# A change to a kernel

A Trainium2 kernel in Tile for eight cores. Each change is traced through the code before it is run; then its result is given, and at the end why.

## The inputs

From the reference program:

~~~python
kernel_name = 'mk_macaron_d2_jaxref_r8_6435d7'
~~~

The reference program's inputs, by name, type and shape, before any split over the cores:

~~~text
L0_attn_x: bfloat16 [8, 256, 128]
L0_attn_Wq: bfloat16 [4, 128, 128]
L0_attn_bq: bfloat16 [4, 128]
L0_attn_Wk: bfloat16 [4, 128, 128]
L0_attn_bk: bfloat16 [4, 128]
L0_attn_Wv: bfloat16 [4, 128, 128]
L0_attn_bv: bfloat16 [4, 128]
L0_attn_Wo: bfloat16 [4, 128, 128]
L0_attn_bo: bfloat16 [4, 128]
L0_attn_ln1_s: bfloat16 [4, 128]
L0_attn_ln1_b: bfloat16 [4, 128]
L0_attn_W1: bfloat16 [4, 128, 512]
L0_attn_b1: bfloat16 [4, 512]
L0_attn_W2: bfloat16 [4, 512, 128]
L0_attn_b2: bfloat16 [4, 128]
L0_attn_ln2_s: bfloat16 [4, 128]
L0_attn_ln2_b: bfloat16 [4, 128]
L0_ffn_router_w: bfloat16 [8, 128]
L0_ffn_experts_bias: bfloat16 [8]
L0_ffn_w1: bfloat16 [8, 128, 256]
L0_ffn_w3: bfloat16 [8, 128, 256]
L0_ffn_w2: bfloat16 [8, 256, 128]
L0_ffn_sw1: bfloat16 [1, 128, 256]
L0_ffn_sw3: bfloat16 [1, 128, 256]
L0_ffn_sw2: bfloat16 [1, 256, 128]
L1_attn_W_attn: bfloat16 [128, 384]
L1_attn_b_attn: bfloat16 [384]
L1_attn_W_proj: bfloat16 [128, 128]
L1_attn_b_proj: bfloat16 [128]
L1_ffn_gate_w: bfloat16 [8, 128]
L1_ffn_w1: bfloat16 [8, 128, 512]
L1_ffn_w2: bfloat16 [8, 512, 128]
~~~

## The kernel

This version passes the check below. Parts that the changes do not touch are left out, as marked.

~~~python
import ml_dtypes
import numpy as np
import concourse.bass as bass
import concourse.tile as tile
from concourse import mybir
from concourse.kernels.custom_comms.mesh import tile_mesh_allgather_device
F32 = mybir.dt.float32
F16 = mybir.dt.float16
BF = mybir.dt.bfloat16
ACT = mybir.ActivationFunctionType
OP = mybir.AluOpType
AX = mybir.AxisListType
ET = mybir.EngineType
def input_shard_spec():
    return {"L0_attn_x": (("core_a", "core_b", "hbm"), None, None)}
class K:
    def __init__(self, tc, ins, outs):
        self.tc, self.nc, self.ins, self.outs = tc, tc.nc, ins, outs
        self.n = 0
        self.nst = {1e-5: 0, 1e-6: 0}
        self.pre = {}
    def w(self, shape, dt, tag, bufs=None):
        self.n += 1
        return self.work.tile(shape, dt, tag=tag, name=f"{tag}_{self.n}", bufs=bufs)
    def p(self, shape, dt, tag):
        self.n += 1
        return self.psum.tile(shape, dt, tag="bank", name=f"{tag}_{self.n}")
    def c(self, shape, dt, name):
        return self.const.tile(shape, dt, name=name)
    def inl(self, arr, dt, name, eng=None):
        arr = np.ascontiguousarray(arr)
        t = self.c(list(arr.shape), dt, name)
        src = self.nc.inline_tensor(arr)
        (eng or self.nc.sync).dma_start(out=t[:], in_=src[:])
        return t
# ... lines 36 to 63 left out
        nc, ins = self.nc, self.ins
# ... lines 65 to 67 left out
        W1, W3, W2 = {}, {}, {}
        def ld(e0, n, names, engs):
            t1 = self.c([128, n, 256], BF, f"mw1_{e0}")
            t3 = self.c([128, n, 256], BF, f"mw3_{e0}")
            t2 = self.c([128, n, 2, 128], BF, f"mw2_{e0}")
            a, b, c = names
            s = 0 if e0 == 8 else e0
            engs[0].dma_start(out=t1[:], in_=ins[a][s:s + n].rearrange("e d h -> d e h"))
            engs[1].dma_start(out=t3[:], in_=ins[b][s:s + n].rearrange("e d h -> d e h"))
            engs[2].dma_start(out=t2[:], in_=ins[c][s:s + n].rearrange("e (c p) d -> p e c d", p=128))
            for i in range(n):
                W1[e0 + i], W3[e0 + i], W2[e0 + i] = t1[:, i], t3[:, i], t2[:, i]
# ... lines 80 to 90 left out
        nc, ins = self.nc, self.ins
# ... lines 92 to 146 left out
        self.sel = self.inl(ssrc.astype(bf), BF, "sel")
# ... lines 148 to 157 left out
    def stats(self, z, eps):
        nc = self.nc
        st = self.st[eps][:, self.nst[eps]]
        self.nst[eps] += 1
        nc.vector.bn_stats(out=st[:, 0:6], in_=z)
        mv = self.w([128, 2], F32, "mv", bufs=4)
        nc.vector.bn_aggr(out=mv[:], in_=st)
        rs = self.w([128, 1], F32, "rs", bufs=4)
        self.last_pow = nc.gpsimd.tensor_tensor(out=rs[:], in0=mv[:, 1:2], in1=self.nhalf[:], op=OP.pow)
        return mv, rs
    def ln(self, z, eps, dt, tag, bufs=4):
        mv, rs = self.stats(z, eps)
        xh = self.w([128, 128], dt, tag, bufs=bufs)
        self.nc.vector.tensor_scalar(out=xh[:], in0=z, scalar1=mv[:, 0:1], scalar2=rs[:], op0=OP.subtract, op1=OP.mult)
        return xh
    def lnT(self, x, eps, precise):
        nc = self.nc
        hi = self.w([128, 256], F16, "xhi")
        lo = self.w([128, 256], BF, "xlo") if precise else None
        sts = [self.pre.pop(c) if c in self.pre else self.bn(x[c], eps) for c in range(2)]
        mr = [self.agg(sts[c]) for c in range(2)]
        pts = []
        for c in range(2):
            xh = self.w([128, 128], F32 if precise else F16, "xhf" if precise else "xhh", bufs=4)
            nc.vector.tensor_scalar(out=xh[:], in0=x[c], scalar1=mr[c][0][:, 0:1], scalar2=mr[c][1][:], op0=OP.subtract, op1=OP.mult)
            pt = self.p([128, 128], F32 if precise else F16, "sm")
            nc.tensor.transpose(out=pt[:], in_=xh[:], identity=(self.idf if precise else self.idh)[:])
            pts.append(pt)
        for c in range(2):
            s = slice(c * 128, (c + 1) * 128)
            if precise:
                nc.scalar.copy(out=hi[:, s], in_=pts[c][:])
            elif c == 1:
                nc.vector.tensor_copy(out=hi[:, s], in_=pts[c][:])
            else:
                nc.scalar.copy(out=hi[:, s], in_=pts[c][:])
        if precise:
            for c in range(2):
                s = slice(c * 128, (c + 1) * 128)
                nc.vector.tensor_tensor(out=lo[:, s], in0=pts[c][:], in1=hi[:, s], op=OP.subtract)
        return [hi, lo] if precise else [hi]
    def mmg(self, out, pairs):
        for i, (l, r) in enumerate(pairs):
            self.nc.tensor.matmul(out, lhsT=l, rhs=r, start=(i == 0), stop=(i == len(pairs) - 1))
    def rowsT(self, src, n, tag, f32=False):
        nc = self.nc
        pt = self.p([128, n], BF, "sm")
        nc.tensor.transpose(out=pt[:], in_=src[:], identity=self.idb[0:n, 0:n])
        t = self.c([128, n], BF, tag)
        nc.vector.tensor_copy(out=t[:], in_=pt[:])
        if not f32:
            return t
        t2 = self.c([128, n], F32, tag + "f")
        nc.vector.tensor_copy(out=t2[:], in_=pt[:])
        return t, t2
    def router(self, xs):
        nc = self.nc
        pl = self.p([128, 2, 8], F32, "sm")
        for c in range(2):
            s = slice(c * 128, (c + 1) * 128)
            self.mmg(pl[:, c], [(self.ones[:, 0:128], self.ebias[:])] + [(t[:, s], self.rwT[:]) for t in xs])
        lg = self.w([128, 2, 8], F32, "lg")
        nc.vector.tensor_copy(out=lg[:], in_=pl[:])
# ... lines 221 to 223 left out
        df = self.w([128, 2, 1], F32, "df")
        nc.vector.tensor_tensor(out=df[:], in0=m8[:, :, 0:1], in1=m8[:, :, 1:2], op=OP.subtract)
        th = self.w([128, 2, 1], F32, "th")
        nc.scalar.activation(out=th[:], in_=df[:], func=ACT.Tanh, scale=0.5)
        cw = self.w([128, 9, 2], F32, "cw")
        nc.gpsimd.memset(cw[:, 8], 0.5)
        return lg, m8, th, cw
    def router2(self, r, v=None):
# ... lines 232 to 238 left out
        for c in range(2):
            c1 = self.w([128, 8], F32, "c1")
            v.tensor_scalar(out=c1[:], in0=lg[:, c], scalar1=m8[:, c, 0:1], scalar2=wa[:, c], op0=OP.is_ge, op1=OP.mult)
            c2 = self.w([128, 8], F32, "c2")
            v.tensor_scalar(out=c2[:], in0=lg[:, c], scalar1=m8[:, c, 1:2], scalar2=wb[:, c], op0=OP.is_ge, op1=OP.mult)
            v.tensor_tensor(out=cw[:, 0:8, c], in0=c1[:], in1=c2[:], op=OP.add)
        return cw
    def moe_precise(self, x):
        nc = self.nc
        xs = self.lnT(x, 1e-5, True)
        self.rwT = self.rowsT(self.rw, 8, "rwT")
        self.load_late()
        W1, W3, W2 = self.mw
        acc = list(x)
        seq = [8] + list(range(8))
        cw, hs_ = None, {}
        with self.tc.manual_schedule(engines={ET.PE, ET.DVE}):
            for n in range(11):
                if n < 9:
                    e = seq[n]
                    pg = self.p([128, 2, 256], F32, "big")
                    pu = self.p([128, 2, 256], F32, "big")
                    for pp, W in ((pg, W1), (pu, W3)):
                        for hc in range(2):
                            hs = slice(hc * 128, (hc + 1) * 128)
                            self.mmg(pp[:, hc], [(W[e][:, hs], t[:]) for t in xs])
                    sg = self.w([128, 2, 256], F32, "sg", bufs=3)
                    h32 = self.w([128, 2, 256], F32, "h32", bufs=4)
# ... lines 267 to 271 left out
                    for hv in ([slice(0, 2)] if n < 8 else [slice(0, 1), slice(1, 2)]):
                        self.last_act = nc.scalar.copy(out=hh[:, hv], in_=h32[:, hv])
                    if 1 <= n <= 7:
                        nc.gpsimd.tensor_tensor(out=hl[:], in0=h32[:], in1=hh[:], op=OP.subtract)
                    hs_[n] = (hh, hl)
                if n == 0:
                    rt, h0 = self.router(xs), (hl, h32, hh)
                if n == 1:
                    nc.vector.tensor_tensor(out=h0[0][:], in0=h0[1][:], in1=h0[2][:], op=OP.subtract)
                    cw = self.router2(rt)
                if n >= 2:
                    m = n - 2
                    e = seq[m]
                    po = self.p([128, 2, 128], F32, "sm")
                    for c in range(2):
                        s = slice(c * 128, (c + 1) * 128)
                        self.mmg(po[:, c], [(t[:, hc, s], W2[e][:, hc]) for t in hs_[m] for hc in range(2)])
                    for c in range(2):
                        na = self.w([128, 128], F32, f"acc{c}", bufs=3)
# ... lines 291 to 293 left out
                if n == 8:
                    for hv in (0, 1):
                        nc.vector.tensor_tensor(out=hl[:, hv], in0=h32[:, hv], in1=hh[:, hv], op=OP.subtract)
        return acc
    def moe_fast(self, x):
        nc = self.nc
        W1, W3, W2 = self.mw
        pacc = None
        seq = [8, 7, 0, 1, 2, 3, 4, 5, 6]
        cw, hs_, po, pd = None, {}, None, {}
        with self.tc.manual_schedule(engines={ET.PE}):
            pg0 = self.p([128, 2, 256], F32, "big")
            self.warm_after(pg0[:], 16)
            xs = self.lnT(x, 1e-5, False)
            for n in range(13):
                if n < 9:
                    e = seq[n]
                    pg = pg0 if n == 0 else self.p([128, 2, 256], F32, "big")
                    pu = self.p([128, 2, 256], F32, "big")
                    for pp, W in ((pg, W1), (pu, W3)):
                        for hc in range(2):
                            hs = slice(hc * 128, (hc + 1) * 128)
                            self.mmg(pp[:, hc], [(W[e][:, hs], xs[0][:])])
                    if n == 0:
                        cw = self.router2(self.router(xs), nc.gpsimd)
                        pacc = self.p([128, 2, 128], F32, "sm")
                    sg = self.w([128, 2, 256], F16, "sgh", bufs=3)
                    self.last_act = nc.scalar.activation(out=sg[:], in_=pg[:], func=ACT.Silu)
                    hh = self.w([128, 2, 256], F16, "hh16", bufs=4)
                    nc.vector.tensor_tensor(out=hh[:], in0=sg[:], in1=pu[:], op=OP.mult)
                    hs_[n] = hh
                m = n - 2
                if 0 <= m < 9:
                    e = seq[m]
                    if m % 2 == 0:
                        po = self.p([128, 2, 2, 128], F32, "big")
                    for c in range(2):
                        s = slice(c * 128, (c + 1) * 128)
                        self.mmg(po[:, m % 2, c], [(hs_[m][:, hc, s], W2[e][:, hc]) for hc in range(2)])
                    if m % 2 == 1 or m == 8:
                        k = m // 2
                        pd[k] = self.w([128, 2, 2, 128], F16, "prod")
                        for q in range(2 if m < 8 else 1):
                            e = seq[2 * k + q]
                            if k in (1, 3):
                                for c in range(2):
# ... lines 340 to 348 left out
    def addx(self, x, pacc):
        out = []
        for c in range(2):
            t = self.w([128, 128], F32, f"acc{c}", bufs=3)
            self.nc.vector.tensor_tensor(out=t[:], in0=pacc[:, c], in1=x[c], op=OP.add)
            self.pre[c] = self.bn(t[:], 1e-5)
            out.append(t[:])
        return out
    def preload(self, func):
        with self.tc.issue_after(self.last_act.ins):
            self.nc.scalar.preload_act_table(func)
    def mm(self, o, l, r_, st=False, sp=False):
        return self.nc.tensor.matmul(o, lhsT=l, rhs=r_, start=st, stop=sp, skip_group_check=True)
    def warm_after(self, t, n):
        with self.tc.issue_after(self.last_pe.ins):
            self.warm(t, n)
    def warm(self, t, n, cols=512):
        for _ in range(n):
            self.mm(t, self.ones[:, 0:128], self.brow[:, 0, 0:cols], st=True, sp=True)
    def br(self, i, nm, j=None):
        o, n = self.boff[nm]
        if j is not None:
            o, n = o + j * 128, 128
        return self.brow[:, i, o:o + n]
    def bn(self, z, eps):
        nc = self.nc
        st = self.st[eps][:, self.nst[eps]]
        self.nst[eps] += 1
        nc.vector.bn_stats(out=st[:, 0:6], in_=z)
        return st
    def agg(self, st):
        nc = self.nc
        mv = self.w([128, 2], F32, "mv", bufs=4)
        nc.vector.bn_aggr(out=mv[:], in_=st)
        rs = self.w([128, 1], F32, "rs", bufs=4)
        self.last_pow = nc.gpsimd.tensor_tensor(out=rs[:], in0=mv[:, 1:2], in1=self.nhalf[:], op=OP.pow)
        return mv, rs
    def xhat(self, z, mr, tag="xhf"):
        xh = self.w([128, 128], F32, tag, bufs=4)
        self.nc.vector.tensor_scalar(out=xh[:], in0=z, scalar1=mr[0][:, 0:1], scalar2=mr[1][:], op0=OP.subtract, op1=OP.mult)
        return xh
    def xhat16(self, z, mr):
        xh = self.w([128, 128], F16, "xhh", bufs=4)
        self.nc.vector.tensor_scalar(out=xh[:], in0=z, scalar1=mr[0][:, 0:1], scalar2=mr[1][:], op0=OP.subtract, op1=OP.mult)
        return xh
    def tr16(self, xh):
        pt = self.p([128, 128], F16, "sm")
        self.nc.tensor.transpose(out=pt[:], in_=xh[:], identity=self.idh[:])
        return pt
    def affine3(self, z, mr, which, i, tag):
        nc = self.nc
        y0 = self.w([128, 128], F32, "y0", bufs=2)
        nc.gpsimd.tensor_scalar(out=y0[:], in0=z[:], scalar1=mr[0][:, 0:1], scalar2=mr[1][:], op0=OP.subtract, op1=OP.mult)
        return self.affine(y0, which, i, tag)
    def tr(self, xh, n=0):
        pt = self.p([128, 512], F32, "sm")
        self.warm(pt[:], n)
        self.nc.tensor.transpose(out=pt[:, 0:128], in_=xh[:], identity=self.idf[:])
        return pt[:, 0:128]
    def split_hi(self, pt, i):
        hi = self.w([128, 128], F16, "xhi1", bufs=4)
        if i is None:
            self.nc.scalar.copy(out=hi[:], in_=pt[:])
        else:
            self.nc.scalar.mul(out=hi[:], in_=pt[:], mul=self.lncf[:, 8 + i:9 + i])
        return hi
    def split_lo(self, pt, hi, i):
        lo = self.w([128, 128], BF, "xlo1", bufs=4)
        if i is None:
            self.nc.vector.tensor_tensor(out=lo[:], in0=pt[:], in1=hi[:], op=OP.subtract)
        else:
            self.nc.vector.scalar_tensor_tensor(out=lo[:], in0=pt[:], scalar=self.lncf[:, 8 + i:9 + i], in1=hi[:], op0=OP.mult, op1=OP.subtract)
        return lo
    def affine(self, xh, which, i, tag):
        nc = self.nc
        y1 = self.w([128, 128], F32, "y1", bufs=2)
        nc.gpsimd.tensor_tensor(out=y1[:], in0=xh[:], in1=self.lnb[which + "_s"][:, i], op=OP.mult)
        y2 = self.w([128, 128], F32, tag, bufs=4)
        nc.gpsimd.tensor_tensor(out=y2[:], in0=y1[:], in1=self.lnb[which + "_b"][:, i], op=OP.add)
        return y2[:]
    def qkv_bias(self, i):
        A = []
        for c in range(2):
            tk = self.p([128, 128], F32, "big")
            tq = self.p([128, 2, 128], F32, "big")
            t = (tk[:], tq[:, 0], tq[:, 1])
            for n, nm in enumerate(("k", "q", "v")):
                self.mm(t[n], self.br(i, "b" + nm), self.ones[:, 0:128], st=(n < 2))
                if i:
                    self.mm(t[n], self.aw["W" + nm][:, i], self.lncb[:, 11 + i:12 + i].broadcast_to([128, 128]))
            A.append(t)
        return A
    def qkv(self, A, i, xp, last):
        for n, nm in enumerate(("k", "q", "v")):
            self.mm(A[n], self.aw["W" + nm][:, i], xp[:], sp=last)
    def attn(self, x0):
        with self.tc.manual_schedule(engines={ET.PE, ET.Activation, ET.DVE, ET.Pool}):
# ... lines 446 to 448 left out
            mr = [self.agg(st[0])]
            st.append(self.bn(x0[1], 1e-5))
            mr.append(self.agg(st[1]))
            self.lncb, self.lncf = self.rowsT(self.lnrow, 16, "lnc", f32=True)
            A = self.qkv_bias(0)
            xh = [self.xhat(x0[0], mr[0], "xres")]
            pt = [self.tr(xh[0])]
            xh.append(self.xhat(x0[1], mr[1], "xres"))
            pt.append(self.tr(xh[1]))
            hi = [self.split_hi(pt[c], None) for c in range(2)]
            self.qkv(A[0], 0, hi[0], False)
# ... lines 460 to 466 left out
    def attn_block(self, i, x, nxt, x0):
        nc = self.nc
        C = range(2)
        S = [slice(c * 128, (c + 1) * 128) for c in C]
# ... lines 471 to 477 left out
        def ex(c, s):
            self.last_act = nc.scalar.activation(out=ekq[c][:, s], in_=A[c][s], func=ACT.Exp, bias=self.neg1[:])
        def kst(c):
            nc.vector.scalar_tensor_tensor(out=kk[c][:], in0=ekq[c][:, 0], scalar=1.0, in1=A[c][0], op0=OP.min, op1=OP.max, accum_out=ks[:, c:c + 1])
        def kvst(c):
            t = self.w([128, 128], F32, "kvt")
            nc.vector.scalar_tensor_tensor(out=t[:], in0=kk[c][:], scalar=1.0, in1=A[c][2], op0=OP.mult, op1=OP.mult, accum_out=kv[:, c:c + 1])
        e1 = [self.w([128, 128], F32, f"e1{c}") for c in C]
        def e1t(c, v):
            v.tensor_scalar(out=e1[c][:], in0=ekq[c][:, 1], scalar1=1.0, scalar2=-1.0, op0=OP.min, op1=OP.add)
        def qst(c):
            nc.vector.scalar_tensor_tensor(out=qq[c][:], in0=e1[c][:], scalar=1.0, in1=A[c][1], op0=OP.add, op1=OP.max)
# ... lines 490 to 501 left out
        self.preload(ACT.Gelu_apprx_tanh)
        e1t(0, nc.gpsimd)
        kst(0)
        kvst(0)
# ... lines 506 to 509 left out
        kg = self.w([128, 1], F32, "kg")
        nc.gpsimd.tensor_scalar(out=kg[:], in0=ks[:, 0:1], scalar1=ks[:, 1:2], scalar2=1e-30, op0=OP.add, op1=OP.max)
        rk2 = self.w([128, 1], F32, "rk2")
        nc.gpsimd.tensor_tensor(out=rk2[:], in0=kg[:], in1=self.neg1[:], op=OP.pow)
        qst(0)
        kvst(1)
        den = [self.w([128, 128], F32, f"den{c}") for c in C]
        npsi = [self.w([128, 128], F16, f"npsi{c}") for c in C]
        nc.vector.tensor_scalar(out=den[0][:], in0=qq[0][:], scalar1=nks6[:], scalar2=-1.0, op0=OP.mult, op1=OP.add)
        qst(1)
        kvs = self.w([128, 1], F32, "kvs")
        nc.gpsimd.tensor_tensor(out=kvs[:], in0=kv[:, 0:1], in1=kv[:, 1:2], op=OP.add)
        cc = self.w([128, 1], F32, "cvec")
        nc.gpsimd.tensor_tensor(out=cc[:], in0=kvs[:], in1=rk2[:], op=OP.mult)
        chl = self.w([128, 2], BF, "chl")
        nc.gpsimd.tensor_copy(out=chl[:, 0:1], in_=cc[:])
        nc.gpsimd.tensor_tensor(out=chl[:, 1:2], in0=cc[:], in1=chl[:, 0:1], op=OP.subtract)
        with nc.allow_low_precision(reason="correction factor enters the matmul in f16"):
            nc.vector.reciprocal(out=npsi[0][:], in_=den[0][:])
        nc.scalar.activation(out=den[1][:], in_=qq[1][:], func=ACT.Identity, scale=nks6[:], bias=self.neg1[:])
        wo = self.aw["Wo"][:, i]
        wof = self.w([128, 128], F16, "wof")
        nc.scalar.mul(out=wof[:], in_=wo, mul=cc[:])
        with nc.allow_low_precision(reason="correction factor enters the matmul in f16"):
            nc.vector.reciprocal(out=npsi[1][:], in_=den[1][:])
        for c in C:
# ... lines 536 to 538 left out
        for c in C:
            for f in range(4):
                self.mm(ph[c][f // 2][:, f % 2], self.br(i, "b1", f), self.ones[:, 0:128], st=(f % 2 == 0))
        self.warm(pf[1][:], 3)
        for c in C:
            self.mm(pf[c][:, 0:128], self.ones[:, 0:128], self.br(i, "b2"), st=True)
        def gg(c):
            a1 = self.w([128, 128], F32, "a1")
            nc.scalar.activation(out=a1[:], in_=pa[c][:], func=ACT.Gelu_apprx_tanh)
            a2 = self.w([128, 128], F32, "a2")
            nc.scalar.activation(out=a2[:], in_=a1[:], func=ACT.Gelu_apprx_tanh)
            return a2
        def zz(a, r):
            z = self.w([128, 128], F32, "z", bufs=4)
            nc.vector.tensor_tensor(out=z[:], in0=a[:], in1=r, op=OP.add)
            return z
# ... lines 555 to 558 left out
        z1 = zz(a1_, x[1])
        m0 = self.agg(s0)
        s1 = self.bn(z1[:], 1e-6)
        m1 = self.agg(s1)
        xh0 = self.xhat16(z0[:], m0)
        p0 = self.tr16(xh0)
        nhi = [self.w([128, 128], F16, f"nhi{c}") for c in C]
        xh1 = self.xhat16(z1[:], m1)
        p1 = self.tr16(xh1)
        nc.vector.tensor_scalar(out=nhi[0][:], in0=p0[:], scalar1=self.lncf[:, i:i + 1], scalar2=self.lncf[:, 4 + i:5 + i], op0=OP.mult, op1=OP.add)
        nc.vector.tensor_scalar(out=nhi[1][:], in0=p1[:], scalar1=self.lncf[:, i:i + 1], scalar2=self.lncf[:, 4 + i:5 + i], op0=OP.mult, op1=OP.add)
        t1 = self.w([128, 128], F32, "y1d")
        nc.vector.scalar_tensor_tensor(out=t1[:], in0=z1[:], scalar=m1[0][:, 0:1], in1=self.lnb["ln1_s"][:, i], op0=OP.subtract, op1=OP.mult)
        x11 = self.w([128, 128], F32, "y2", bufs=4)
        nc.vector.scalar_tensor_tensor(out=x11[:], in0=t1[:], scalar=m1[1][:], in1=self.lnb["ln1_b"][:, i], op0=OP.mult, op1=OP.add)
        x1 = [self.affine3(z0, m0, "ln1", i, "y2"), x11[:]]
        if i == 3:
            xb = []
            for c in C:
                t = self.w([128, 128], F32, "xb")
                nc.gpsimd.tensor_tensor(out=t[:], in0=x0[c], in1=self.lnb["ln2_b"][:, i], op=OP.add)
                xb.append(t)
        hh = []
        for c in C:
            for f in range(4):
                self.mm(ph[c][f // 2][:, f % 2], self.aw["W1"][:, i, f * 128:(f + 1) * 128], nhi[c][:], sp=True)
        for c in C:
            h = self.w([128, 4, 128], F16, "hB")
            for f in (0, 2):
                nc.scalar.activation(out=h[:, f:f + 2], in_=ph[c][f // 2][:], func=ACT.Gelu_apprx_tanh)
            hh.append(h)
        fo = []
        for c in C:
            for f in range(4):
                self.last_pe = self.mm(pf[c][:, 0:128], hh[c][:, f], self.aw["W2"][:, i, f], sp=(f == 3))
            t = self.w([128, 128], F32, "fo")
            self.last_act = nc.scalar.activation(out=t[:], in_=pf[c][:, 0:128], func=ACT.Gelu_apprx_tanh)
            fo.append(t)
        self.preload(ACT.Exp if i < 3 else ACT.Silu)
        z0 = zz(fo[0], x1[0])
        b0 = self.bn(z0[:], 1e-6)
        if i == 3:
            m0 = self.agg(b0)
            def last(c, z, m, t0):
                t = self.w([128, 128], F32, f"acc{c}", bufs=3)
                nc.vector.scalar_tensor_tensor(out=t[:], in0=t0[:], scalar=m[1][:], in1=xb[c][:], op0=OP.mult, op1=OP.add)
                self.pre[c] = self.bn(t[:], 1e-5)
                return t[:]
            z1 = zz(fo[1], x1[1])
            m1 = self.agg(self.bn(z1[:], 1e-6))
            ts = []
            for z, m in ((z0, m0), (z1, m1)):
                t0 = self.w([128, 128], F32, "xhf", bufs=4)
                nc.vector.scalar_tensor_tensor(out=t0[:], in0=z[:], scalar=m[0][:, 0:1], in1=self.lnb["ln2_s"][:, i], op0=OP.subtract, op1=OP.mult)
                ts.append(t0)
            return [last(0, z0, m0, ts[0]), last(1, z1, m1, ts[1])], None
        z1 = zz(fo[1], x1[1])
        m0 = self.agg(b0)
        A2 = self.qkv_bias(i + 1)
        s1 = self.bn(z1[:], 1e-6)
        m1 = self.agg(s1)
        xh0 = self.xhat(z0[:], m0)
        p0 = self.tr(xh0, 2)
        xh1 = self.xhat(z1[:], m1)
        p1 = self.tr(xh1)
        hi0 = self.split_hi(p0, i)
        hi1 = self.split_hi(p1, i)
        self.qkv(A2[0], i + 1, hi0, False)
        lo0 = self.split_lo(p0, hi0, i)
        self.qkv(A2[0], i + 1, lo0, True)
        xo = [self.affine(xh0, "ln2", i, "xres"), self.affine(xh1, "ln2", i, "xres")]
        return xo, (p1, hi1, A2)
    def ff_begin(self, pre):
        nc = self.nc
        if pre:
            self.preload(ACT.Exp)
        self.sm = self.w([128, 2, 1], F32, "smx")
        self.ph0 = self.p([128, 2, 256], F32, "big")
        self.xT = self.w([128, 256], F16, "xhi")
        self.ex = self.w([128, 2, 8], F32, "ex")
        self.mr, self.xh = {}, {}
    def ff_agg(self, c):
        self.mr[c] = self.agg(self.pre.pop(c))
    def ff_xh(self, c, xc):
        self.xh[c] = self.xhat16(xc, self.mr[c])
    def ff_T(self, c):
        nc = self.nc
        s = slice(c * 128, (c + 1) * 128)
        pt = self.tr16(self.xh[c])
        if c == 0:
            nc.scalar.copy(out=self.xT[:, s], in_=pt[:])
        else:
            nc.vector.tensor_copy(out=self.xT[:, s], in_=pt[:])
    def ff_r(self, c):
        nc = self.nc
        pl = self.p([128, 8], F32, "sm")
        self.mmg(pl[:], [(self.xT[:, c * 128:(c + 1) * 128], self.gwT[:])])
        nm = self.w([128, 1], F32, "nm")
        nc.vector.tensor_reduce(out=nm[:], in_=pl[:], axis=AX.X, op=OP.max, negate=True)
        self.last_act = nc.scalar.activation(out=self.ex[:, c], in_=pl[:], func=ACT.Exp, bias=nm[:], accum_out=self.sm[:, c])
    def ffn1(self, x, final=False):
        if not hasattr(self, "gwT"):
            self.gwT = self.rowsT(self.gw, 8, "gwT")
        with self.tc.manual_schedule(engines={ET.PE, ET.Activation, ET.DVE}):
            return self.ffn1_body(x, final)
    def ffn1_body(self, x, final):
        nc = self.nc
        xs = []
        if not final:
            self.ff_begin(True)
            self.warm_after(self.ph0[:], 8)
            for c in range(2):
                self.ff_agg(c)
            for c in range(2):
                self.ff_xh(c, x[c])
            for c in range(2):
                self.ff_T(c)
            for c in range(2):
                self.ff_r(c)
            self.preload(ACT.Gelu)
        else:
            for c in range(2):
                xh = self.w([128, 128], F16, "fxh")
                nc.gpsimd.tensor_copy(out=xh[:], in_=x[c])
                xl = self.w([128, 128], BF, "fxl")
                nc.gpsimd.tensor_tensor(out=xl[:], in0=x[c], in1=xh[:], op=OP.subtract)
                xs.append((xh, xl))
        xT, ph0, ex = self.xT, self.ph0, self.ex
        sm = self.sm
        rc = self.w([128, 2, 1], F32, "rc")
        pr = self.w([128, 2, 8], F32, "pp")
        npr = self.w([128, 2, 8], F32, "npr")
        p3 = self.w([128, 2, 24], BF, "p3")
        r1 = self.w([128, 2, 8], F32, "r1")
        rcb = rc[:].broadcast_to([128, 2, 8])
        def probs():
            nc.vector.tensor_scalar(out=sm[:], in0=sm[:], scalar1=2.0, scalar2=None, op0=OP.mult)
            nc.vector.reciprocal(out=rc[:], in_=sm[:])
            nc.vector.tensor_tensor(out=p3[:, :, 0:8], in0=ex[:], in1=rcb, op=OP.mult)
            nc.vector.tensor_tensor(out=pr[:], in0=ex[:], in1=rcb, op=OP.mult)
            nc.vector.tensor_tensor(out=p3[:, :, 8:16], in0=pr[:], in1=p3[:, :, 0:8], op=OP.subtract)
            nc.vector.tensor_tensor(out=r1[:], in0=pr[:], in1=p3[:, :, 0:8], op=OP.subtract)
            nc.vector.tensor_tensor(out=p3[:, :, 16:24], in0=r1[:], in1=p3[:, :, 8:16], op=OP.subtract)
            nc.gpsimd.tensor_scalar(out=npr[:], in0=pr[:], scalar1=-1.0, scalar2=None, op0=OP.mult)
        pT = self.pTc
        rank = self.w([128, 8, 2], F32, "rank")
        g = self.w([128, 8, 2], F32, "g")
        hh, po, st = {}, {}, {"pacc": None}
        def W(e):
            hh[e] = self.w([128, 4, 256], F16, "hF", bufs=4)
            for q in range(2):
                ph = ph0 if (e == 0 and q == 0) else self.p([128, 2, 256], F32, "big")
                for f in range(2):
                    ff = q * 2 + f
                    self.mmg(ph[:, f], [(self.fw1[e][:, ff * 128:(ff + 1) * 128], xT[:])])
                self.last_act = nc.scalar.activation(out=hh[e][:, 2 * q:2 * q + 2], in_=ph[:], func=ACT.Gelu)
        def out(e):
            n, k = e // 2, e % 2
            if e >= 6:
                n, k = e - 3, 0
            if n not in po:
                po[n] = self.p([128, 2 if n < 3 else 1, 2, 128], F32, "big")
            for c in range(2):
                s = slice(c * 128, (c + 1) * 128)
                self.mmg(po[n][:, k, c], [(hh[e][:, f, s], self.fw2[e][:, f]) for f in range(4)])
        def trp():
            ptp = self.p([24, 2, 128], BF, "sm")
            for c in range(2):
                nc.tensor.transpose(out=ptp[:, c], in_=p3[:, c], identity=self.idb[:])
            nc.vector.tensor_copy(out=pT[0:24], in_=ptp[:])
        SG = {(3, 1), (5, 1), (7, 1)}
        def pb(n):
            pbt = self.p([128, 2, 256], F32, "sm")
            for k in range(2):
                self.mmg(pbt[:, k], [(self.esel[:, 2 * n + k], pT[:])])
            pbs[n] = pbt
        def cmp(n):
            for k in range(2):
                for c in range(2):
                    e = 2 * n + k
                    if (e, c) in SG:
                        continue
                    junk = self.w([128, 256], BF, "junk")
                    nc.vector.tensor_scalar(out=junk[:], in0=pbs[n][:, k], scalar1=pr[:, c, e:e + 1], scalar2=0.0, op0=OP.is_gt, op1=OP.add,
                                            accum_out=rank[:, e, c:c + 1])
        def sgn(n):
            for k in range(2):
                for c in range(2):
                    e = 2 * n + k
                    if (e, c) in SG:
                        junk = self.w([128, 256], BF, "junka")
                        sr = self.w([128, 1], F32, "sr")
                        nc.scalar.activation(out=junk[:], in_=pbs[n][:, k], func=ACT.Sign, bias=npr[:, c, e:e + 1], accum_out=sr[:])
                        self.last_rank = nc.gpsimd.tensor_scalar(out=rank[:, e, c:c + 1], in0=sr[:], scalar1=0.5, scalar2=127.75, op0=OP.mult, op1=OP.add)
        def gat(n):
            nc.vector.scalar_tensor_tensor(out=g[:, 2 * n:2 * n + 2], in0=rank[:, 2 * n:2 * n + 2], scalar=64.0,
                                           in1=pr[:, :, 2 * n:2 * n + 2].rearrange("p c e -> p e c"), op0=OP.is_lt, op1=OP.mult)
        pbs, pd = {}, {}
        def prod(n):
            if n < 3:
                pd[n] = self.w([128, 2, 2, 128], F16, "prodf", bufs=4)
                nc.vector.tensor_tensor(out=pd[n][:], in0=po[n][:], in1=g[:, 2 * n:2 * n + 2, :, None].broadcast_to([128, 2, 2, 128]), op=OP.mult)
            else:
                pd[n] = self.w([128, 1, 2, 128], F16, "prodg", bufs=2)
                nc.vector.tensor_tensor(out=pd[n][:, 0], in0=po[n][:, 0], in1=g[:, n + 3, :, None].broadcast_to([128, 2, 128]), op=OP.mult)
        def base():
            st["pacc"] = self.p([128, 2, 128], F32, "sm")
            for s_ in range(2):
                for c, (xh, xl) in enumerate(xs):
                    self.mm(st["pacc"][:, s_], self.perm[:, c, s_], xh[:], st=(s_ == 0 and c == 0))
                    self.mm(st["pacc"][:, s_], self.perm[:, c, s_], xl[:])
        def summ(n):
            pacc = st["pacc"]
            for k in range(2 if n < 3 else 1):
                if not xs:
                    self.last_pe = nc.tensor.matmul(pacc[:], lhsT=self.idh[:], rhs=pd[n][:, k], start=(n == 0 and k == 0), stop=(n == 4))
                    continue
                for c in range(2):
                    for s_ in range(2):
                        self.last_pe = self.mm(pacc[:, s_], self.perm[:, c, s_], pd[n][:, k, c], sp=(n == 4))
        def mask():
            if not final:
                with self.tc.issue_after(self.last_rank.ins):
                    self.attn1_mask()
        seq = "W0 W1 P t0 b0 b1 c0 W2 o0 c1 s1 g0 W3 o1 p0 b2 W4 o2 c2 s2 g1 b3 W5 o3 p1 c3 s3 W6 o4 g2 W7 o5 p2 B0 S0 S1 m0 o6 g3 p3 S2 o7 p4 S3 S4"
        fns = dict(W=W, o=out, P=probs, t=trp, b=pb, c=cmp, s=sgn, g=gat, p=prod, S=summ, B=base, m=mask)
        for t in seq.split():
            fns[t[0]]() if t[0] in "PtBm" else fns[t[0]](int(t[1]))
        pacc = st["pacc"]
        return pacc if final else self.addx(x, pacc)
    def attn1_consts(self):
        nc = self.nc
        self.wqm = self.c([128, 4, 128], BF, "wqm")
        self.bqm = self.c([128, 4, 128], BF, "bqm")
        self.pTc = self.c([128, 2, 128], BF, "pT")
        nc.gpsimd.memset(self.pTc[:], 0.0)
        self.mneg = []
        for k in range(3):
            t = self.c([128, 128], F32, f"mneg{k}")
            nc.gpsimd.memset(t[:], 0.0)
            self.mneg.append(t)
        self.va = []
        for c in range(2):
            t = self.c([128, 16, 9], F16, f"va{c}")
            nc.gpsimd.memset(t[:, :, 8:9], 1.0)
            self.va.append(t)
    def attn1_mask(self):
        nc = self.nc
        nc.gpsimd.tensor_tensor(out=self.wqm[:], in0=self.wattn[:, None, 0:128].broadcast_to([128, 4, 128]), in1=self.cm[:], op=OP.mult)
        nc.gpsimd.tensor_tensor(out=self.bqm[:], in0=self.brow2[:, None, 0:128].broadcast_to([128, 4, 128]), in1=self.cm[:], op=OP.mult)
    def attn1(self, x):
        with self.tc.manual_schedule(engines={ET.PE, ET.Activation, ET.DVE}):
            return self.attn1_body(x)
    def attn1_body(self, x):
        nc = self.nc
        mm, mneg, va = self.mm, self.mneg, self.va
        self.preload(ACT.Exp)
        R = [slice(32 * g, 32 * g + 32) for g in range(4)]
        mqb = self.mq2[:, None, 128:256].broadcast_to([128, 4, 128])
        mkb = self.mk2[:, None, 128:256].broadcast_to([128, 4, 128])
        mq2b = self.mq2[:, None, 128:256].broadcast_to([128, 2, 128])
        mk2b = self.mk2[:, None, 128:256].broadcast_to([128, 2, 128])
        pq = [self.p([128, 4, 128], F32, "big") for c in range(2)]
        with self.tc.issue_after(self.last_pe.ins):
            for c in range(2):
                for j in range(4):
                    mm(pq[c][:, j], self.bqm[:, j], self.ones[:, 0:128], st=(j == 0))
            pS = [self.p([128, 4, 128], F32, "big") for g in range(4)]
            for g in range(4):
                mm(pS[g][:], self.idb[:], mqb, st=True)
        xT = self.lnT(x, 1e-5, False)[0]
        S = [slice(0, 128), slice(128, 256)]
        kT = self.w([128, 256], F16, "kT", bufs=1)
        qm = [self.w([128, 4, 128], F16, f"qm{c}", bufs=1) for c in range(2)]
        def kq_proj(c, kcopy):
            pk = self.p([128, 128], F32, "sm")
            mm(pk[:], self.brow2[:, 128:256], self.ones[:, 0:128], st=True)
            mm(pk[:], self.wattn[:, 128:256], xT[:, S[c]], sp=True)
            for j in range(4):
                mm(pq[c][:, j], self.wqm[:, j], xT[:, S[c]], sp=True)
            kcopy(out=kT[:, S[c]], in_=pk[:])
            nc.scalar.mul(out=qm[c][:], in_=pq[c][:], mul=8.0 ** -0.5)
        kq_proj(0, nc.vector.tensor_copy)
        for j in range(4):
            for g in range(4):
                mm(pS[g][:, j], qm[0][R[g], j], kT[R[g], 0:128], sp=True)
        kq_proj(1, nc.scalar.copy)
        for c in range(2):
            pv = self.p([128, 128], F32, "sm")
            mm(pv[:], self.ones[:, 0:128], self.brow2[:, 256:384], st=True)
            mm(pv[:], xT[:, S[c]], self.wattn[:, 256:384], sp=True)
            nc.scalar.copy(out=va[c][:, :, 0:8], in_=pv[:].rearrange("p (h d) -> p h d", d=8))
        P0 = self.w([128, 16, 128], F16, "P0", bufs=1)
        P1 = self.w([128, 16, 2, 128], F16, "P1", bufs=1)
        S1, ST = {}, {}
        def s1(j2, gs):
            for g in gs:
                S1[j2, g] = self.p([128, 2, 256], F32, "big")
                mm(S1[j2, g][:, :, 128:256], self.idb[:], mq2b, st=True)
            for jj in range(2):
                for g in gs:
                    mm(S1[j2, g][:, jj], qm[1][R[g], 2 * j2 + jj], kT[R[g], :], sp=True)
        def mx0(g):
            nc.vector.tensor_reduce(out=mneg[0][:, 32 * g:32 * g + 4], in_=pS[g][:], axis=AX.X, op=OP.max, negate=True)
        def mx1(j2, g):
            o = 32 * g + 2 * j2
            nc.vector.tensor_reduce(out=mneg[1 + j2][:, o:o + 2], in_=S1[j2, g][:], axis=AX.X, op=OP.max, negate=True)
        def mxT(k, cp):
            pt = self.p([128, 128], F32, "sm")
            nc.tensor.transpose(out=pt[:], in_=mneg[k][:], identity=self.idf[:])
            t = self.w([128, 128], F16, f"mT{k}", bufs=1)
            cp(out=t[:], in_=pt[:])
            return t
        def fill(k, gs):
            for g in gs:
                t = ST[k, g] = self.p([128, 4, 128] if k == 0 else [128, 2, 2, 128], F32, "big")
                mm(t[:] if k == 0 else t[:, :, 1], self.idb[:], mkb if k == 0 else mk2b, st=True)
        def kq(k, gs):
            for r in range(4):
                for g in gs:
                    if k == 0:
                        mm(ST[k, g][:, r], kT[R[g], 0:128], qm[0][R[g], r])
                    else:
                        jj, kh = r // 2, r % 2
                        mm(ST[k, g][:, jj, kh], kT[R[g], kh * 128:kh * 128 + 128], qm[1][R[g], 2 * (k - 1) + jj])
        def sel(k, gs, mT):
            for r in range(4):
                for g in gs:
                    if k == 0:
                        mm(ST[k, g][:, r], self.sel[R[g], r], mT[R[g], :], sp=True)
                    else:
                        jj, kh = r // 2, r % 2
                        mm(ST[k, g][:, jj, kh], self.sel[R[g], 2 * (k - 1) + jj], mT[R[g], :], sp=True)
        def exps(k, gs):
            for g in gs:
                o = P0[:, 4 * g:4 * g + 4] if k == 0 else P1[:, 4 * g + 2 * (k - 1):4 * g + 2 * k]
                self.last_act = nc.scalar.activation(out=o, in_=ST[k, g][:], func=ACT.Exp)
        py, out = [None, None], [None, None]
        def fin_a(c):
            rr = self.w([128, 16, 1], F32, "rr")
            nc.vector.reciprocal(out=rr[:], in_=py[c][:, :, 8:9])
            yy = self.w([128, 16, 8], F16, "yy")
            nc.vector.tensor_tensor(out=yy[:], in0=py[c][:, :, 0:8], in1=rr[:].broadcast_to([128, 16, 8]), op=OP.mult)
            return yy
        def fin_b(c, yy):
            pt = self.p([128, 128], F16, "big")
            nc.tensor.transpose(out=pt[:], in_=yy[:].rearrange("p h d -> p (h d)"), identity=self.idh[:])
            if c:
                self.ff_T(0)
            yT = self.w([128, 128], F16, "yT")
            nc.vector.tensor_copy(out=yT[:], in_=pt[:])
            po = self.p([128, 128], F32, "big")
            mm(po[:], self.ones[:, 0:128], self.brow2[:, 384:512], st=True)
            self.last_pe = mm(po[:], yT[:], self.wproj[:], sp=True)
            na = self.w([128, 128], F32, f"acc{c}", bufs=3)
            nc.vector.tensor_tensor(out=na[:], in0=po[:], in1=x[c], op=OP.add)
            self.pre[c] = self.bn(na[:], 1e-5)
            out[c] = na[:]
        ALL, A3 = range(4), range(3)
        s1(0, ALL)
        for g in ALL:
            mx0(g)
        fill(0, A3)
        m0 = mxT(0, nc.scalar.copy)
        kq(0, A3)
        for g in ALL:
            mx1(0, g)
        sel(0, A3, m0)
        exps(0, A3)
        s1(1, (0, 1))
        fill(0, [3])
        kq(0, [3])
        sel(0, [3], m0)
        m1 = mxT(1, nc.scalar.copy)
        exps(0, [3])
        s1(1, (2, 3))
        for g in ALL:
            mx1(1, g)
        fill(1, ALL)
        kq(1, ALL)
        sel(1, ALL, m1)
        exps(1, ALL)
        fill(2, ALL)
        kq(2, ALL)
        m2 = mxT(2, nc.vector.tensor_copy)
        sel(2, ALL, m2)
        exps(2, ALL)
        py[0] = self.p([128, 16, 9], F32, "sm")
        for h in range(16):
            mm(py[0][:, h], P0[:, h], va[0][:, h], st=True, sp=True)
        self.ff_begin(False)
        fin_b(0, fin_a(0))
        self.ff_agg(0)
        self.warm(self.ph0[:], 1)
        py[1] = self.p([128, 16, 9], F32, "sm")
        for j2 in range(2):
            for g in range(4):
                for h in (4 * g + 2 * j2, 4 * g + 2 * j2 + 1):
                    for kh in range(2):
                        mm(py[1][:, h], P1[:, h, kh], va[kh][:, h], st=(kh == 0), sp=(kh == 1))
                if j2:
                    self.warm(self.ph0[:, 0], 1, 256)
        yy = fin_a(1)
        self.ff_xh(0, out[0])
        fin_b(1, yy)
        self.ff_r(0)
        self.ff_agg(1)
        self.warm(self.ph0[:], 3)
        self.ff_xh(1, out[1])
        self.ff_T(1)
        self.ff_r(1)
        self.preload(ACT.Gelu)
        return out
    def gather(self, x):
        nc, tc = self.nc, self.tc
        mine = self.c([128, 2, 128], BF, "mine")
        every = self.c([128, 8, 256], BF, "every")
        nc.vector.tensor_copy(out=mine[:], in_=x[:])
        with tc.collective(replica_groups=[list(range(8))], shared_outs=[every[:]], sems=1) as cc:
            (recv,) = cc.sems
            cc.remote_dma_broadcast_einops(every[:], mine[:].rearrange("p c f -> p (c f)"), remote_sem=recv, repeat="R p f -> S p R f")
            cc.wait_inc(recv, 16, acquire=[every[:]])
        nc.sync.dma_start(out=self.outs[0].rearrange("b (p s) d -> p b (s d)", s=2), in_=every[:])
    def run(self):
        tc, nc = self.tc, self.nc
        with tc.tile_pool(name="const", bufs=1) as self.const, tc.tile_pool(name="work", bufs=2) as self.work, \
                tc.tile_pool(name="ps", bufs=8, space=bass.MemoryType.PSUM) as self.psum:
# ... lines 986 to 995 left out
def kernel(tc, ins, outs):
    K(tc, ins, outs).run()
~~~

## The check

Each version is built for the chip and then run in the instruction-level simulator with its race detector on. The run must end, and the outputs must be finite and agree with the reference within bounds. A version can fail by a data race, a semaphore race, a deadlock, NaN or inf, wrong values, a read of memory that it has not written, or a refusal by the build. The simulator fills memory that was never written with NaN and refuses most reads of bytes that still belong to an earlier tile. Tile gives a tile its slot at its first write; tiles of one tag take their slots in the order in which the code first writes them, while other ready work may be reordered; a deadlock over slots is found when the kernel is built.

## Change 1, to the kernel above

~~~diff
--- before.py
+++ after.py
@@ -677,12 +677,13 @@
                 self.ff_r(c)
             self.preload(ACT.Gelu)
         else:
-            for c in range(2):
-                xh = self.w([128, 128], F16, "fxh")
-                nc.gpsimd.tensor_copy(out=xh[:], in_=x[c])
-                xl = self.w([128, 128], BF, "fxl")
-                nc.gpsimd.tensor_tensor(out=xl[:], in0=x[c], in1=xh[:], op=OP.subtract)
-                xs.append((xh, xl))
+            with self.tc.issue_after(self.last_pow.ins):
+                for c in range(2):
+                    xh = self.w([128, 128], F16, "fxh")
+                    nc.gpsimd.tensor_copy(out=xh[:], in_=x[c])
+                    xl = self.w([128, 128], BF, "fxl")
+                    nc.gpsimd.tensor_tensor(out=xl[:], in0=x[c], in1=xh[:], op=OP.subtract)
+                    xs.append((xh, xl))
         xT, ph0, ex = self.xT, self.ph0, self.ex
         sm = self.sm
         rc = self.w([128, 2, 1], F32, "rc")
@@ -726,7 +727,7 @@
             for c in range(2):
                 nc.tensor.transpose(out=ptp[:, c], in_=p3[:, c], identity=self.idb[:])
             nc.vector.tensor_copy(out=pT[0:24], in_=ptp[:])
-        SG = {(3, 1), (5, 1), (7, 1)}
+        SG = {(4, 0), (4, 1), (5, 0), (5, 1)}
         def pb(n):
             pbt = self.p([128, 2, 256], F32, "sm")
             for k in range(2):
@@ -780,7 +781,7 @@
             if not final:
                 with self.tc.issue_after(self.last_rank.ins):
                     self.attn1_mask()
-        seq = "W0 W1 P t0 b0 b1 c0 W2 o0 c1 s1 g0 W3 o1 p0 b2 W4 o2 c2 s2 g1 b3 W5 o3 p1 c3 s3 W6 o4 g2 W7 o5 p2 B0 S0 S1 m0 o6 g3 p3 S2 o7 p4 S3 S4"
+        seq = "W0 W1 P t0 b0 b2 c0 W2 o0 W3 b1 c1 g0 s2 o1 p0 W4 b3 o2 g1 p1 c3 W5 o3 B0 S0 W6 o4 S1 g2 g3 W7 o5 p2 m0 o6 p3 S2 o7 p4 S3 S4"
         fns = dict(W=W, o=out, P=probs, t=trp, b=pb, c=cmp, s=sgn, g=gat, p=prod, S=summ, B=base, m=mask)
         for t in seq.split():
             fns[t[0]]() if t[0] in "PtBm" else fns[t[0]](int(t[1]))
@@ -873,16 +874,16 @@
             for g in gs:
                 t = ST[k, g] = self.p([128, 4, 128] if k == 0 else [128, 2, 2, 128], F32, "big")
                 mm(t[:] if k == 0 else t[:, :, 1], self.idb[:], mkb if k == 0 else mk2b, st=True)
-        def kq(k, gs):
-            for r in range(4):
+        def kq(k, gs, rs=range(4)):
+            for r in rs:
                 for g in gs:
                     if k == 0:
                         mm(ST[k, g][:, r], kT[R[g], 0:128], qm[0][R[g], r])
                     else:
                         jj, kh = r // 2, r % 2
                         mm(ST[k, g][:, jj, kh], kT[R[g], kh * 128:kh * 128 + 128], qm[1][R[g], 2 * (k - 1) + jj])
-        def sel(k, gs, mT):
-            for r in range(4):
+        def sel(k, gs, mT, rs=range(4)):
+            for r in rs:
                 for g in gs:
                     if k == 0:
                         mm(ST[k, g][:, r], self.sel[R[g], r], mT[R[g], :], sp=True)
@@ -923,21 +924,26 @@
         kq(0, A3)
         for g in ALL:
             mx1(0, g)
-        sel(0, A3, m0)
+        fill(0, [3])
+        for r in range(4):
+            sel(0, A3, m0, (r,))
+            kq(0, [3], (r,))
+        sel(0, [3], m0)
         exps(0, A3)
         s1(1, (0, 1))
-        fill(0, [3])
-        kq(0, [3])
-        sel(0, [3], m0)
-        m1 = mxT(1, nc.scalar.copy)
-        exps(0, [3])
         s1(1, (2, 3))
         for g in ALL:
             mx1(1, g)
-        fill(1, ALL)
-        kq(1, ALL)
-        sel(1, ALL, m1)
-        exps(1, ALL)
+        m1 = mxT(1, nc.scalar.copy)
+        exps(0, [3])
+        fill(1, A3)
+        kq(1, A3)
+        sel(1, A3, m1)
+        exps(1, A3)
+        fill(1, [3])
+        kq(1, [3])
+        sel(1, [3], m1)
+        exps(1, [3])
         fill(2, ALL)
         kq(2, ALL)
         m2 = mxT(2, nc.vector.tensor_copy)
~~~

### Trace

1. The hunks, in order.
 a. `ffn1_body`, final branch: the `fxh`/`fxl` block on Pool goes under `issue_after(self.last_pow.ins)`. Tags `fxh`, `fxl`, two tiles each.
 b. `SG` changes from `{(3, 1), (5, 1), (7, 1)}` to `{(4, 0), (4, 1), (5, 0), (5, 1)}`. It touches `rank`, `junk`, `junka`, `sr`.
 c. `seq` of `ffn1_body` is rewritten. It touches PSUM tiles `ph`, `pbt`, `po[n]`, `pacc`, and SBUF tiles `hF`, `prodf`, `prodg`, `rank`, `g`.
 d. `kq` and `sel` in `attn1_body` gain `rs=range(4)`.
 e. The block of softmax steps in `attn1_body` is reordered. It touches `ST[k, g]`, `S1[1, g]`, the `mxT` tiles and the 8 slots of tag `bank`.

2. Hunk a. Can the added edge close a cycle? `last_pow` is the most recent `nc.gpsimd.tensor_tensor(... op=OP.pow)`, traced earlier by `agg` or `stats`. It runs on Pool and needs only statistics of tiles traced before it. The block's operands are `x[c]`, also traced earlier. An edge from an older instruction to a newer one closes no cycle of data dependencies. `fxh` and `fxl` have two buffers from `bufs=2` and two tiles each, so no slot is waited for. All operands are in SBUF, legal for GpSimd. The hunk closes.

3. Hunk b, coverage of `rank`. `cmp(n)` skips pairs in `SG` and `sgn(n)` does only those. n=0: e=0,1 by `c0`. n=1: e=2,3 by `c1`. n=2: all four pairs by `s2`, and no `c2` is needed. n=3: e=6,7 by `c3`. Every `rank[:, e, c]` has one writer. The sign formula `0.5*sr + 127.75` turns a count difference over 256 tokens into a count of larger ones: with one equal element (the token itself) it gives count + 0.25, compared `is_lt` 64.0, so the selection matches. `npr` is written in `probs()` for all e and c before `s2`. `self.last_rank` is set by `s2` before `m0` in `seq`. This closes.

4. Hunk c, letters. The new `seq` is "W0 W1 P t0 b0 b2 c0 W2 o0 W3 b1 c1 g0 s2 o1 p0 W4 b3 o2 g1 p1 c3 W5 o3 B0 S0 W6 o4 S1 g2 g3 W7 o5 p2 m0 o6 p3 S2 o7 p4 S3 S4". W0–W7, o0–o7, b0–b3, g0–g3, p0–p4 and S0–S4 are all present. The order of each reader against its writers remains.

5. `gat`. `g0` follows `c0`; `g1` follows `c1`; `g2` follows `s2`; `g3` follows `c3`. Each reads `rank[:, 2n:2n+2]`, fully written by then. `pbs[n]` is set by `b` before `c` or `s` uses it: b0<c0, b1<c1, b2<s2, b3<c3. These close.

6. `prod` against `out`. `out(e)` uses `n, k = e // 2, e % 2` for e<6: e=0,1 give po[0], e=2,3 give po[1], e=4,5 give po[2]; e=6 gives n=3, k=0 and e=7 gives n=4, k=0. `prod(n)` for n<3 reads all of it: `in0=po[n][:]`, shape [128, 2, 2, 128].
 n=0: o0, o1, then p0. Complete.
 n=1: the order is "o2 g1 p1 c3 W5 o3". At p1, only `out(2)` has been traced, which wrote `po[1][:, 0]`. Does anything else write `po[1][:, 1]` before p1? `po[n] = self.p(...)` only declares the tile; its sole writers are the `mmg(po[n][:, k, c], ...)` lines. For k=1 they come from `out(3)`, after p1. So nothing does.
 n=2: o4, o5, then p2. Complete. n=3: o6 before p3. n=4: o7 before p4. Complete.

7. What p1 reads. `po[1]` is 2*2*128*4 = 2048 bytes per partition, a full bank. `out(2)` writes bytes 0–1023, bytes 1024–2047 have no write from this tile. The first matmul's start flag clears the written-bits of the bank but not its data, as the Trainium skill's PSUM page says, so it is not a write of the other half. The slot has belonged to earlier tiles of tag `bank`, used throughout the preceding blocks. The upper half therefore still carries another tile's bytes. The read by `nc.vector.tensor_tensor(out=pd[n][:], in0=po[n][:], ...)` takes them.

8. Could the tracker place p1 after o3? Dependencies follow the trace order: p1 precedes o3, so the edge between them is write-after-read, o3 waiting for p1. DVE and PE are also manually scheduled in `ffn1`. Both are ordered, hence no race, but in the wrong direction. No schedule gives p1 the product of expert 3.

9. Could the build stop earlier on slots? Slot count in the new `seq`: after `b1` at most `pbs[0]`, `pbs[1]`, `pbs[2]`, `po[0]` and two `ph` of W3 are needed, 6 of 8. `pbs[0]` is freed by c0, `pbs[2]` by s2 on ACT after W3's activations, `po[0]` by p0, whose inputs are o1 and g0, all earlier. `po[1]` ends with o3, `pbs[3]` with c3. Then `pacc` takes one, and `po[2]` one, with two `ph`. No first write waits on a later instruction. `hF` has 4 buffers: before W3, o0 is done; before W4, o1; before W5, o2; before W6, o3; before W7, o4. `prodf` has 4 for 3 tiles. `junka` and `sr` have 2, and their consumers follow directly. No cycle.

10. Hunk d. The default `rs=range(4)` keeps old calls the same; `(r,)` does a single value of `r`. Legal.

11. Hunk e, slots. After `mx0` frees the four pS, S1[0,·] hold 4, fill(0,A3) makes 7, and `mxT(0)` 8. `mx1(0, g)` on DVE frees four before `fill(0, [3])`. ST[0,·] hold 4, and s1(1) for all four g brings 8. `mx1(1, g)` and `exps(0, A3)` free seven before the remaining fills need them, and `mxT(1)` takes one. ACT order is exps(0,A3), copy of m1, exps(0,[3]), with inputs earlier on PE. No cycle.

12. Hunk e, data. `fill(0, [3])` starts bank ST[0,3] before `kq(0, [3], (r,))` adds, then `sel(0, [3], m0)`, then exps. For A3, each r gets its `sel` before `exps(0, A3)`. Row group 3 writes ST[0,3] while groups 0–2 write their own banks, so no two row tiles share one. `mneg[1]` is filled by `mx1(0, g)` before `mxT(1)`, and `mneg[2]` by `mx1(1, g)` before `mxT(2)`. All close.

13. Lines left out (`run` and others) do not decide this: `ffn1_body` uses the one `seq` for both final and non-final calls. The only fault found is p1 before o3, certain on every schedule in which `ffn1` runs. Forecast: the simulator refuses the read of `po[1][:, 1]`, bytes of an earlier tile or never written, before any wrong value reaches the output.

Verdict before the run: it reads memory that it has not written, or goes out of bounds (chance of passing: 2 in 100).

### Result

The version read memory that it had not written, or went out of bounds.

~~~text
concourse.bass_interp.WorkerFailure: Worker process crashed during simulation: 1 (exit code 1), 2 (exit code 1), 3 (exit code 1), 4 (exit code 1), 5 (exit code 1), 6 (exit code 1), 7 (exit code 1), 8 (exit code 1)
Worker 1 raised RuntimeError: Attempt to read data for psum tensor big_555_1904 (id: 145) accessed memory that's potentially conflicting with
- big_535_1846 (line 27, id: 139)
~~~

## Trying a fix

Step 6 found it. Counting names back through `seq`, big_555 (id 145) is `po[1]`, and big_535 (id 139, made at line 27 in `p`) is W3's first `ph`, whose bytes `p1` meets in the unwritten half. `p1` must follow `o3`; no other `prod` is early.

~~~diff
--- before.py
+++ after.py
@@ -782,5 +782,5 @@
                 with self.tc.issue_after(self.last_rank.ins):
                     self.attn1_mask()
-        seq = "W0 W1 P t0 b0 b2 c0 W2 o0 W3 b1 c1 g0 s2 o1 p0 W4 b3 o2 g1 p1 c3 W5 o3 B0 S0 W6 o4 S1 g2 g3 W7 o5 p2 m0 o6 p3 S2 o7 p4 S3 S4"
+        seq = "W0 W1 P t0 b0 b2 c0 W2 o0 W3 b1 c1 g0 s2 o1 p0 W4 b3 o2 g1 c3 W5 o3 p1 B0 S0 W6 o4 S1 g2 g3 W7 o5 p2 m0 o6 p3 S2 o7 p4 S3 S4"
         fns = dict(W=W, o=out, P=probs, t=trp, b=pb, c=cmp, s=sgn, g=gat, p=prod, S=summ, B=base, m=mask)
         for t in seq.split():
~~~

With `p1` after `o3`, both halves of `po[1]` are written before the product, and `S1` still follows `p1`. At W5 the live tiles are `po[1]`, `pbs[3]` and the `ph` tiles; `po[1]` stays until `p1`, the releases of the others rest on earlier work, so the eight slots suffice. `prodf` has four buffers for three tiles. The remaining risk is a fault in the reordered `attn1_body` that this one hid; its slots and starts count out cleanly. Chance of passing: 92 in 100.

The patched version passed the check.

The pass confirms that moving `p1` behind `o3` removes the refused read; the patched version was not run on a chip. The patch cures the fault: `prod(1)` now multiplies the outputs of experts 2 and 3. It gives up only the early place of `p1`, so `c3` now stands ahead of it. The other hunks passed together in this run; none was tested alone. The printed `seq` shows no second place to mend.

## Why change 1 failed

The check's own rule decides: the simulator refuses most reads of bytes that still belong to an earlier tile, and `p1` makes such a read. Tile orders accesses as traced, so `o3` placed after `p1` waits for it and cannot supply it. Before the change "W5 o3 p1" kept both writers ahead.

The result on a chip would be wrong (not run): the Trainium skill's PSUM page says unwritten bytes stay readable, so expert 3's gate would multiply stale numbers and `summ(1)` would add them.

The trace in hindsight. The forecast was right. Step 6 decided it by writing out what `out(2)` and `out(3)` store before `p1` reads `po[1]` whole; the 2048 and 0–1023 of step 7 recount correctly.

Two slips had no effect on the verdict. Step 4 says that "The order of each reader against its writers remains", which is false: the old `seq` had `o3` before `p1` and the new one has `p1` before `o3`, as step 6 then shows. Step 9 says of `junka` and `sr` that "their consumers follow directly", but nothing reads `junka`; only `sr` has a reader, the Pool `tensor_scalar`.

The message settles only the `po[1]` read. The patched version keeps the other hunks, so its pass settles in the check the doubts over slots and data in steps 2, 3, 11 and 12. Step 9 concerns the `seq` in which the two versions differ. There the failing version's own build speaks, since a deadlock over slots is found when the kernel is built and this version reached the simulation. Step 13 set the left-out `run` aside, and the result did not turn on it.

To carry over. When a string of step letters is reordered, list for each read every step that writes a part of what it must find there, and check that all of them stand before the reader; here `p1` needs both `o2` and `o3`.
